# A change to a kernel

A Trainium2 kernel in raw Bass. Each change is traced through the code before it is run; then its result is given, and at the end why.

## The inputs

The reference program's inputs, by name, type and shape:

~~~text
x: float32 [128, 64, 128]
adj: float32 [128, 64, 64]
L0_gnn_W1: float32 [128, 64]
L0_gnn_b1: float32 [128]
L0_gnn_W2: float32 [128, 128]
L0_gnn_b2: float32 [128]
L0_gnn_Wa: float32 [128, 128]
L0_gnn_Wd1: float32 [128, 128]
L0_gnn_bd1: float32 [128]
L0_gnn_Wd2: float32 [128, 128]
L0_gnn_bd2: float32 [128]
L1_gnn_W: float32 [128, 128]
L1_gnn_b_lin: float32 [128]
L1_gnn_att_w1: float32 [128, 256]
L1_gnn_att_b1: float32 [128]
L1_gnn_att_w2: float32 [1, 128]
L1_gnn_att_b2: float32 [1]
L1_gnn_mlp_w1: float32 [128, 256]
L1_gnn_mlp_b1: float32 [128]
L1_gnn_mlp_w2: float32 [128, 128]
L1_gnn_mlp_b2: float32 [128]
L2_gnn_W: float32 [128, 128]
L2_gnn_b: float32 [128]
L3_gnn_W_msg: float32 [256, 128]
L3_gnn_W_upd: float32 [256, 128]
~~~

## The kernel

This version passes the check below. Parts that the changes do not touch are left out, as marked.

~~~python
from contextlib import ExitStack
import concourse.bass as bass
import numpy as np
from concourse import mybir
F32 = mybir.dt.float32
I32 = mybir.dt.int32
ALU = mybir.AluOpType
ACT = mybir.ActivationFunctionType
AX = mybir.AxisListType.X
P = 128
GRAPHS, NODES = 128, 64
NG = 64
CUTOFF = 5.0
TILES = GRAPHS // 2
PAIRS = NODES * NODES
BANK = 512
BLOCK = 16
BLOCKS = NODES // BLOCK
GT = 8
GROUPS = TILES // GT
GB = GT * P // BANK
CHAINS = 8 // (2 * GB)
# ... lines 23 to 29 stand in the diff
SMALL_SQ = 1.0 / 64
LN_EPS = 1e-5
class Chain:
    def __init__(self, nc, sem, name):
        self.nc, self.sem, self.done = nc, sem(name), 0
        self.signals = {kind: sem(name + "_" + kind) for kind in ("load", "late", "store", "side")}
# ... lines 36 to 38 left out
    def put(self, engine, emit, kind=None, at=0, first=None):
        at += self.done
        for s, count in [(self.sem, at)] * bool(at) + [(self.signals[k], n) for k, n in first]:
            engine.wait_ge(s, count)
        if kind is None:
            emit().then_inc(self.sem, 1)
        else:
            emit(self.signals[kind])
    def step(self, engine, emit):
        first, self.first = self.first, []
        if self.steps is None:
            self.put(engine, emit, first=first)
# ... lines 51 to 54 left out
    def beside(self, kind, engine, emit, signals):
        if self.steps is None:
            self.put(engine, emit, kind, first=self.first)
        else:
            self.steps.append((engine, emit, kind, self.count, self.first))
        self.signalled[kind] += signals
    def side(self, engine, emit, after=False):
        kept = self.first
        if after:
            self.through("side")
        self.beside("side", engine, lambda s: emit().then_inc(s, 1), 1)
        self.first = kept
    def transfer(self, kind, pairs):
        self.beside(kind, self.nc.sync, lambda s: [self.nc.sync.dma_start(dst, src).then_inc(s, 16)
                                                   for dst, src in pairs], 16 * len(pairs))
# ... lines 70 to 72 left out
        before = dict(self.signalled)
# ... lines 74 to 79 left out
def loop_together(turns, chains, body):
    for turn in range(turns):
        lists = [c.write(body, turn, n) for n, c in enumerate(chains)]
        for steps in zip(*lists):
            for c, (engine, emit, kind, at, first) in zip(chains, steps):
                c.put(engine, emit, kind, at, first)
# ... lines 86 to 89 left out
def build(nc, t, out):
    V, A, PE, GP, SP = nc.vector, nc.scalar, nc.tensor, nc.gpsimd, nc.sync
    ctx = ExitStack()
    with ctx:
        def sem(name):
            return ctx.enter_context(nc.semaphore(name))
        def sb(name, shape, dt=F32, where=ctx):
            return where.enter_context(nc.sbuf_tensor(name, shape, dt))
        def dram(name, shape):
            return nc.dram_tensor(name, shape, F32, kind="Internal").ap()
        PS = ctx.enter_context(nc.psum_tensor("PS", [P, 8, BANK], F32))
        def tiles(ap):
            return ap.rearrange("(t p) d -> p t d", p=P)
        x_in = tiles(t["x"].rearrange("b n d -> (b n) d"))
        x_out = tiles(out.rearrange("b n d -> (b n) d"))
        adj_pairs = t["adj"].rearrange("b i j -> b (i j)")
# ... lines 106 to 111 stand in the diff
        own_d = dram("own_d", [GRAPHS, BLOCKS, 2, BLOCK, P])
        att_d = dram("att_d", [GRAPHS * NODES, NODES])
        chains = [Chain(nc, sem, f"chain_{n}") for n in range(CHAINS)]
        cur = [chains[0], 0]
        def v(emit): cur[0].step(V, emit)
        def a(emit): cur[0].step(A, emit)
        def pe(emit): cur[0].step(PE, emit)
        def gp(emit): cur[0].step(GP, emit)
        def together(body):
            def one(turn, n):
                cur[0], cur[1] = chains[n], n
                body(turn * CHAINS + n, n)
            loop_together(GROUPS // CHAINS, chains, one)
            cur[0], cur[1] = chains[0], 0
            for c in chains:
                c.through("side")
                if c.signalled["store"]:
                    c.through("store")
                c.step(SP, lambda: SP.nop())
        def load(pairs):
            cur[0].transfer("load", pairs)
            cur[0].through("load")
        def store(pairs): cur[0].transfer("store", pairs)
        def stored(): cur[0].through("store")
        def beside(): cur[0].through("side")
        def const(name, shape):
            return sb(name, shape)
        W = {n: const("w_" + n, [P, P]) for n in
             ("WaT", "W2T", "Wd1T", "Wd2T", "WT", "Wm1LT", "Wm1RT", "Wm2T", "Wg", "Wmsg_s", "Wmsg_r", "Wub", "WsT", "WrT")}
        WrlT = const("WrlT", [P, 2 * P])
        W3 = const("W3", [P, 3 * P])
# ... lines 143 to 159 stand in the diff
                                    base=0, pattern=[[-1, P]], channel_multiplier=1))
        gp(lambda: GP.memset(ones[:], 1.0))
        gp(lambda: GP.memset(big[:, TILES * P:], 0.0))
        gp(lambda: GP.memset(w2sel[:], 0.0))
# ... lines 164 to 167 left out
        def across(ap):
            return ap.rearrange("(o n) -> o n", o=1).broadcast_to([P, ap.shape[0]])
        load([
            (W["WaT"][:], t["WaT"]), (W["W2T"][:], t["W2T"]), (W["Wd1T"][:], t["Wd1T"]),
            (W["Wd2T"][:], t["Wd2T"]), (W["WT"][:], t["WT"]), (W["Wm2T"][:], t["Wm2T"]),
            (W["Wm1LT"][:], t["Wm1T"][0:P, :]), (W["Wm1RT"][:], t["Wm1T"][P:2 * P, :]),
            (W["Wg"][:], t["L2_gnn_W"]),
            (W["Wmsg_s"][:], t["L3_gnn_W_msg"][0:P, :]), (W["Wmsg_r"][:], t["L3_gnn_W_msg"][P:2 * P, :]),
            (W["Wub"][:], t["L3_gnn_W_upd"][P:2 * P, :]), (W3[:, P:2 * P], t["L3_gnn_W_upd"][0:P, :]),
            (WrlT[:, 0:P], t["WattT"][P:2 * P, :]), (WrlT[:, P:2 * P], t["WattT"][0:P, :]),
            (W1two[0:NG, :], t["W1T"]), (W1two[NG:P, :], t["W1T"]),
            (cols["b1"][:], column(t["L0_gnn_b1"])), (cols["b2"][:], column(t["L0_gnn_b2"])),
            (cols["bd1"][:], column(t["L0_gnn_bd1"])), (cols["att_b1"][:], column(t["L1_gnn_att_b1"])),
            (cols["mlp_b1"][:], column(t["L1_gnn_mlp_b1"])),
            (cols["att_w2"][:], t["L1_gnn_att_w2"].rearrange("o p -> p o")),
            (cols["att_b2"][:], across(t["L1_gnn_att_b2"])),
            (rows["bd2"][:], across(t["L0_gnn_bd2"])), (rows["hb"][:], across(t["L1_gnn_b_lin"])),
            (rows["mlp_b2"][:], across(t["L1_gnn_mlp_b2"])), (rows["L2_b"][:], across(t["L2_gnn_b"])),
        ])
# ... lines 187 to 199 stand in the diff
        v(lambda: V.tensor_copy(W["WsT"][:], PS[:, 0, 0:P]))
        v(lambda: V.tensor_copy(W["WrT"][:], PS[:, 1, 0:P]))
        v(lambda: V.memset(tmpc[:], -LN2))
        pe(lambda: PE.matmul(PS[:, 2, 0:8], W["W2T"][:], tmpc[:], start=True, stop=True))
        v(lambda: V.tensor_tensor(cols["b2l"][:], cols["b2"][:], PS[:, 2, 0:1], ALU.add))
        pe(lambda: PE.matmul(PS[:, 0, 0:P], W["WsT"][:], W["Wub"][:], start=True, stop=True))
# ... lines 206 to 211 stand in the diff
            else:
                v(lambda: V.tensor_scalar(o, i, s1, s2, op0, op1))
        def tt(o, x, y, op):
            v(lambda: V.tensor_tensor(o, x, y, op))
        def stt(o, x, s, y, op0, op1):
            v(lambda: V.scalar_tensor_tensor(o, x, s, y, op0, op1))
        def recip(o, i):
            v(lambda: V.reciprocal(o, i))
        def act(o, i, f, scale=1.0, bias=0.0):
            a(lambda: A.activation(o, i, f, bias=bias, scale=scale))
        def rsum(o, i):
            v(lambda: V.tensor_reduce(o, i, AX, ALU.add))
        def series(o, q):
            ts(o, q, 1.0 / 11, ALU.mult)
            for d in (9, 7, 5, 3):
                stt(o, o, 1.0 / d, q, ALU.add, ALU.mult)
            ts(o, o, 1.0, ALU.add)
        def artanh_over(o, q, z, ratio, m, w):
            act(w, ratio, ACT.Ln)
            ts(m, z, 0.1, ALU.max)
            recip(m, m)
            stt(w, w, 0.5, m, ALU.mult, ALU.mult)
            series(o, q)
            tt(w, w, o, ALU.subtract)
            ts(m, q, SMALL_SQ, ALU.is_ge)
            tt(w, w, m, ALU.mult)
            tt(o, o, w, ALU.add)
        def artanh(o, z, q, ratio, m, w):
            ts(m, z, -1.0, ALU.mult, 1.0, ALU.add)
            recip(m, m)
            stt(ratio, z, 1.0, m, ALU.add, ALU.mult)
            tt(q, z, z, ALU.mult)
            artanh_over(o, q, z, ratio, m, w)
            tt(o, o, z, ALU.mult)
        with ExitStack() as c0:
            sq = sb("sq0", [P, P], where=c0)
            tt(sq[:], rows["hb"][:], rows["hb"][:], ALU.mult)
            rsum(tmpc[:, 0:1], sq[:])
            act(tmpc[:, 1:2], tmpc[:, 0:1], ACT.Sqrt)
            ts(tmpc[:, 1:2], tmpc[:, 1:2], MIN_NORM, ALU.max)
            recip(tmpc[:, 2:3], tmpc[:, 1:2])
            act(tmpc[:, 3:4], tmpc[:, 1:2], ACT.Tanh)
            ts(tmpc[:, 3:4], tmpc[:, 3:4], MAX_NORM, ALU.min)
            tt(tmpc[:, 3:4], tmpc[:, 3:4], tmpc[:, 2:3], ALU.mult)
# ... lines 256 to 261 stand in the diff
        def bc(col):
            return col.unsqueeze(2).broadcast_to([P, GT, P])
        def brow(row):
            return row[:].unsqueeze(1).broadcast_to([P, GT, P])
        def flat(buf):
            return buf[:].rearrange("p t d -> p (t d)")
        def S(n):
            return smalls[cur[1]][:, n, :]
        def place(n, width=P):
            first = (2 * cur[1] + n) * GB
# ... lines 272 to 291 stand in the diff
                    last = PE.transpose(to[:, k, :], SRC[:, k, :], ident[:])
                return last
# ... lines 294 to 303 stand in the diff
                for c in range(GB):
                    for n, (w, cols_of) in enumerate(parts):
                        last = PE.matmul(to[:, c * BANK:(c + 1) * BANK], w, cols_of(c),
                                         start=n == 0, stop=n == len(parts) - 1)
                return last
            if beside:
                cur[0].side(PE, go, after=True)
            else:
# ... lines 312 to 334 stand in the diff
            return [[sb(f"{n}{tag}{c}", [P, GT, width], where=where) for n in names] for c in range(CHAINS)]
        with ExitStack() as c1:
# ... lines 337 to 344 stand in the diff
                cur[0].side(A, lambda: A.activation(rf, sums, ACT.Copy), after=True)
            for c in chains:
                c.side(SP, lambda: SP.nop())
            for c in chains[1:]:
# ... lines 349 to 352 left out
        yT = sb("yT", [P, TILES * P])
        with ExitStack() as c2:
            filter_stage(nc, c2, PS, adj_pairs, adj_sq, rfT, yT, W1two, W["W2T"], cols)
        nc.all_engine_barrier()
        U = big[:, 0:TILES * NODES].rearrange("p (t j) -> p t j", j=NODES)
        VT = big[:, TILES * NODES:2 * TILES * NODES].rearrange("p (t j) -> p t j", j=NODES)
# ... lines 359 to 393 stand in the diff
                ts(S(6), S(6), MIN_NORM, ALU.max)
                ts(S(7), S(5), ONE_LESS, ALU.min)
                artanh(S(8), S(7), S(9), S(10), S(11), S(12))
                recip(S(13), S(5))
                recip(S(14), S(6))
                tt(S(8), S(8), S(13), ALU.mult)
                tt(S(8), S(8), S(6), ALU.mult)
                act(S(8), S(8), ACT.Tanh)
                ts(S(8), S(8), MAX_NORM, ALU.min)
# ... lines 403 to 410 stand in the diff
                ts(S(17), S(17), MIN_NORM, ALU.max)
# ... lines 412 to 432 stand in the diff
                tt(S(23), S(22), x2, ALU.add)
                tt(S(23), x2_1, S(23), ALU.subtract)
                tt(S(24), x2, x2, ALU.mult)
                tt(S(24), S(24), S(22), ALU.add)
                recip(S(24), S(24))
                tt(S(23), S(23), S(24), ALU.mult)
                tt(S(24), S(23), S(23), ALU.mult)
                tt(S(24), S(24), x2, ALU.mult)
                series(S(25), S(24))
                tt(S(25), S(25), S(23), ALU.mult)
                tt(S(25), S(25), x2_1, ALU.mult)
# ... lines 444 to 455 stand in the diff
                    for k in range(GT):
                        for b in range(2):
                            ri = slice(b * NODES, (b + 1) * NODES)
                            cj = slice(k * NODES, (k + 1) * NODES)
                            PE.matmul(PS[ri, first, cj], HT[:, k, ri], HT[:, k, ri], start=True, stop=True)
                            last = PE.matmul(PS[ri, first + 1, cj], ones[:], MX[:, k, ri], start=True, stop=True)
                    return last
                pe(dots)
                G = PS[:, first, 0:GT * NODES].rearrange("p (t j) -> p t j", j=NODES)
                Y2 = PS[:, first + 1, 0:GT * NODES].rearrange("p (t j) -> p t j", j=NODES)
                def of_i(col):
# ... lines 467 to 498 stand in the diff
        with ExitStack() as c4:
            attend_stage(nc, c4, PS, hw_d, own_d, att_d, U, VT, jmask, imask, w2sel, cols)
# ... lines 501 to 507 stand in the diff
            nc.all_engine_barrier()
            def two_blocks(buf):
# ... lines 510 to 535 stand in the diff
                act(ST[:], sup, ACT.Copy)
                side(UU[:], UU[:], brow(rows["mlp_b2"]), ALU.add)
                wide(1, [(W["Wm1LT"][:], half(SQ)), (W["Wm1RT"][:], half(ST))])
                act(flat(ST), columns(1), ACT.Silu, bias=cols["mlp_b1"][:])
# ... lines 540 to 550 stand in the diff
                recip(S(6), S(6))
                tt(S(6), S(6), S(5), ALU.mult)
                act(S(6), S(6), ACT.Tanh)
                recip(S(7), S(5))
# ... lines 555 to 577 stand in the diff
                ts(S(14), S(14), MAX_NORM, ALU.mult, 1.0, ALU.min)
                tt(S(15), S(13), S(14), ALU.mult)
                ts(S(15), S(15), MIN_NORM, ALU.max)
                ts(S(16), S(15), ONE_LESS, ALU.min)
                artanh(S(17), S(16), S(18), S(19), S(20), S(21))
# ... lines 583 to 629 stand in the diff
CHUNK = 1024
QUARTERS = PAIRS // CHUNK
N_CHUNKS = TILES * 2 * QUARTERS
HALF = PAIRS // 2
H_BUFS, GATE_BUFS, PR_BUFS = 6, 3, 2
# ... lines 635 to 638 left out
G_BUFS = 3
def filter_stage(nc, own, PS, adj_pairs, adj_sq, rfT, yT, W1two, W2T, cols):
    V, A, PE, GP, SP = nc.vector, nc.scalar, nc.tensor, nc.gpsimd, nc.sync
    def sem(name):
        return own.enter_context(nc.semaphore(name))
    def sb(name, shape):
        return own.enter_context(nc.sbuf_tensor(name, shape, F32))
    G = [sb(f"f_gauss{n}", [P, PAIRS]) for n in range(G_BUFS)]
    A2 = [[sb(f"f_sq{h}{b}", [P, HALF]) for b in range(2)] for h in range(2)]
    H = [sb(f"f_h{n}", [P, CHUNK]) for n in range(H_BUFS)]
# ... lines 649 to 660 left out
    def sp_program():
# ... lines 662 to 668 left out
        def load_squares(tile, h, b):
# ... lines 670 to 672 left out
            SP.dma_start(A2[h][b][:], row.broadcast_to([P, HALF])).then_inc(s_sq[h][b], 16)
# ... lines 674 to 681 left out
    def act_program():
        def half_of(tile, h):
            return G[tile % G_BUFS][:, h * HALF:(h + 1) * HALF]
        def squares(tile, h):
            if h == 0:
                A.wait_ge(s_adj[tile % G_BUFS], (tile // G_BUFS + 1) * 32)
            A.activation(half_of(tile, h), half_of(tile, h), ACT.Square, bias=cols["off"][:]).then_inc(s_diff, 1)
        def gauss(tile):
            for h in range(2):
                A.wait_ge(s_diff, 2 * tile + h + 1)
                A.activation(half_of(tile, h), half_of(tile, h), ACT.Exp, scale=COEFF).then_inc(s_gauss, 1)
# ... lines 693 to 695 left out
        for c in range(N_CHUNKS):
            tile, q, b = place(c)
            A.wait_ge(s_pre, c + 1)
            if c >= H_BUFS:
                A.wait_ge(s_post, c - H_BUFS + 1)
            A.activation(H[c % H_BUFS][:], pre(b), ACT.Softplus, bias=cols["b1"][:]).then_inc(s_ssp, 1)
# ... lines 702 to 706 left out
    def pe_program():
        def filters(tile, q):
            PE.wait_ge(s_gauss, 2 * tile + q // 2 + 1)
            if tile or q:
                PE.wait_ge(s_ssp, tile * 8 + 2 * q)
            for n in range(2):
                for b in range(2):
                    r = slice(b * NG, (b + 1) * NG)
                    last = PE.matmul(PS[:, 2 * b + n, :], W1two[r, :],
                                     G[tile % G_BUFS][r, q * CHUNK + n * BANK:q * CHUNK + (n + 1) * BANK],
                                     start=True, stop=True)
                    if n == 1:
                        last.then_inc(s_pre, 1)
        def messages(c):
            PE.wait_ge(s_ssp, c + 1)
            if c >= 2:
                PE.wait_ge(s_prod, c - 1)
            for n in range(2):
                last = PE.matmul(PS[:, 4 + 2 * (c % 2) + n, :], W2T[:], H[c % H_BUFS][:, n * BANK:(n + 1) * BANK],
                                 start=True, stop=True)
            last.then_inc(s_post, 1)
# ... lines 728 to 740 left out
    def gp_program():
        for c in range(N_CHUNKS):
# ... lines 743 to 749 left out
            squares = A2[h][b][:, (q % 2) * CHUNK:(q % 2 + 1) * CHUNK]
            GP.tensor_tensor(by_pair(GATE[c % GATE_BUFS][:]), rf, by_pair(squares), ALU.mult).then_inc(s_gate, 1)
    def dve_program():
        def total(c):
            tile, q, b = place(c)
            first = tile * P + b * NODES + q * (CHUNK // NODES)
            V.wait_ge(s_prod, c + 1)
            V.tensor_reduce(yT[:, first:first + CHUNK // NODES], by_pair(PR[c % PR_BUFS][:]), AX,
                            ALU.add).then_inc(s_sum, 1)
        for c in range(N_CHUNKS):
            V.wait_ge(s_post, c + 1)
            V.wait_ge(s_gate, c + 1)
            if c >= PR_BUFS:
                V.wait_ge(s_sum, c - PR_BUFS + 1)
            V.scalar_tensor_tensor(PR[c % PR_BUFS][:], post(c), cols["b2l"][:], GATE[c % GATE_BUFS][:],
                                   ALU.add, ALU.mult).then_inc(s_prod, 1)
# ... lines 766 to 773 left out
DT = 8
# ... lines 775 to 778 left out
def attend_stage(nc, own, PS, hw_d, own_d, att_d, U, VT, jmask, imask, w2sel, cols):
    V, A, PE, GP, SP = nc.vector, nc.scalar, nc.tensor, nc.gpsimd, nc.sync
    def sem(name):
        return own.enter_context(nc.semaphore(name))
    def sb(name, shape):
        return own.enter_context(nc.sbuf_tensor(name, shape, F32))
    HW = [sb(f"a_hw{n}", [P, P]) for n in range(2)]
    OWN = [sb(f"a_own{n}", [P, BLOCKS, P]) for n in range(2)]
    USRC = sb("a_u", [P, TILES, BLOCKS, NODES // 2])
    VD = [sb(f"a_vd{n}", [P, TILE_PAIRS]) for n in range(2)]
    UD = [sb(f"a_ud{n}", [P, TILE_PAIRS]) for n in range(2)]
    SI = [sb(f"a_silu{n}", [P, CHUNK]) for n in range(SI_BUFS)]
    ATT = [sb(f"a_att{n}", [P, BANK]) for n in range(2)]
    Z = 7
# ... lines 793 to 801 left out
    def sp_program():
# ... lines 803 to 810 left out
        def load_rows(tile):
            before(SP, s_pair, (tile - 1) * 8)
            n = tile % 2
            SP.dma_start(HW[n][:], hw_d[tile * P:(tile + 1) * P, :]).then_inc(s_rows[n], 16)
# ... lines 815 to 817 left out
        def store_att(g):
            SP.wait_ge(s_tanh, g + 1)
            for c in range(4):
                b, j = c // 2, c % 2
                for i in range(BLOCKS):
                    rows = 32 * c + DT * i
# ... lines 824 to 849 left out
    def dve_program():
        for tile in range(TILES):
# ... lines 852 to 854 left out
            V.tensor_tensor(VD[n][:].rearrange("p (i m) -> p i m", m=32),
                            VT[:, tile, :].unsqueeze(2).broadcast_to(shape),
                            jmask[:].unsqueeze(1).broadcast_to(shape), ALU.mult).then_inc(s_vd, 1)
    def pe_program():
        def bank(s, c):
            return PS[:, 2 * ((2 * s + c // 2) % SLOTS) + c % 2, :]
        def inputs(s):
            n = s // 4 % 2
            if s % 4 == 0:
                tile = s // 4
                PE.wait_ge(s_rows[n], (tile // 2 + 1) * 5 * 16)
                PE.wait_ge(s_vd, tile + 1)
                PE.wait_ge(s_ud, tile + 1)
# ... lines 868 to 873 left out
            for c in range(4):
                r = rows_of(c)
                last = PE.matmul(bank(s, c), OWN[n][r, s % BLOCKS, :], UD[n][r, part], start=False, stop=True)
                if c % 2:
                    last.then_inc(s_pair, 1)
        def dots(s):
# ... lines 880 to 883 left out
            PE.wait_ge(s_silu, 2 * s + 2)
            for c in range(4):
                last = PE.matmul(PS[32 * c:32 * c + 32, Z, :], w2sel[:, 32 - lane:64 - lane],
                                 SI[(2 * s + c // 2) % SI_BUFS][:, c % 2 * BANK:(c % 2 + 1) * BANK],
                                 start=head, stop=True, skip_group_check=True)
            last.then_inc(s_dot, 1)
# ... lines 890 to 894 left out
    def act_program():
        def attention(g):
            A.wait_ge(s_dot, (g + 1) * 4 * DT)
            before(A, s_out[g % 2], g // 2 * 16 * 16)
            A.activation(ATT[g % 2][:], PS[:, Z, :], ACT.Tanh, scale=0.5, bias=cols["att_b2"][:]).then_inc(s_tanh, 1)
        for p in range(2 * SETS):
            slot = 2 * (p % SLOTS)
            A.wait_ge(s_pair, p + 1)
            before(A, s_dot, (p - SI_BUFS) // 2 + 1)
            A.activation(SI[p % SI_BUFS][:], PS[:, slot:slot + 2, :].rearrange("p b n -> p (b n)"), ACT.Silu,
                         bias=cols["att_b1"][:]).then_inc(s_silu, 1)
# ... lines 906 to 936 left out
~~~

## The check

Each version is built for the chip and then run in the instruction-level simulator with its race detector on. The run must end, and the outputs must be finite and agree with the reference within bounds. A version can fail by a data race, a semaphore race, a deadlock, NaN or inf, wrong values, a read of memory that it has not written, or a refusal by the build. The simulator fills memory that was never written with NaN and refuses most reads of bytes that still belong to an earlier tile. The race detector takes semaphore waits and drains, with what follows from them, as order. Queue order serves between TensorE's matmuls and transposes, except in the row-tile case below; on another engine it does not order a compute instruction's write after an earlier compute instruction's read, whatever the distance. It also counts as data races, when nothing orders them, two engines on one PSUM bank and 32-partition quadrant, reads included; two matmuls from different row tiles of one tiling mode into one bank and quadrant; and two Pool instructions in which different Q7 cores both read or both write the same 16 partitions, the cores being counted from each operand's start partition. A wait on an engine's compute instruction covers its earlier compute instructions. Most reads of SBUF or PSUM bytes last written under another tensor's name are refused, padding included.

## Change 1, to the kernel above

~~~diff
--- before.py
+++ after.py
@@ -23,7 +23,6 @@
 LN2 = float(np.log(2.0))
 OFFSETS = np.linspace(0.0, CUTOFF, NG, dtype=np.float32)
 COEFF = float(np.float32(-0.5) / ((OFFSETS[1] - OFFSETS[0]) * (OFFSETS[1] - OFFSETS[0])))
-EXP_CAP = 2.0 ** 60
 MIN_NORM = 1e-15
 MAX_NORM = 1.0 - 0.004
 ONE_LESS = 1.0 - 1e-7
@@ -106,6 +105,7 @@
         adj_rows = tiles(t["adj"].rearrange("b i j -> (b i) j"))
         adjT_rows = tiles(t["adjT"].rearrange("b j i -> (b j) i"))
         adj_sq = dram("adj_sq", [GRAPHS, PAIRS])
+        xc_d = dram("xc_d", [GRAPHS * NODES, P])
         x1_d = dram("x1_d", [GRAPHS * NODES, P])
         h_d = dram("h_d", [GRAPHS * NODES, P])
         hw_d = dram("hw_d", [GRAPHS * NODES, P])
@@ -143,17 +143,18 @@
         W1two = const("W1two", [P, P])
         w2sel = const("w2sel", [P, 64])
         cols = {n: const("c_" + n, [P, 1]) for n in
-                ("b1", "b2", "b2l", "bd1", "bd1l", "att_b1", "mlp_b1", "att_w2", "att_b2", "off", "hb2")}
+                ("b1", "b2", "b2l", "bd1", "att_b1", "mlp_b1", "att_w2", "att_b2", "off", "hb2", "wd2m", "bd2m", "wh")}
         rows = {n: const("r_" + n, [P, P]) for n in ("bd2", "hb", "mlp_b2", "L2_b")}
         ident = const("ident", [P, P])
+        same = const("same", [P, NODES])
         ones = const("ones", [P, NODES])
         big = sb("big", [P, TILES * P + NODES])
         rfT = big
         x2_all = const("x2_all", [P, TILES])
+        mean_all = const("mean_all", [P, TILES])
         cs_all = const("cs_all", [P, TILES])
         smalls = [const(f"small{n}", [P, 30, GT]) for n in range(CHAINS)]
         tmpc = const("tmpc", [P, 8])
-        half_col = const("half_col", [P, 1])
         off_i = sb("off_i", [P, 1], I32)
         gp(lambda: GP.memset(ident[:], 0.0))
         gp(lambda: GP.affine_select(out=ident[:], in_=ident[:], compare_op=ALU.not_equal, fill=1.0,
@@ -187,13 +188,13 @@
         jmask, imask = const("jmask", [P, P // 4]), const("imask", [P, BLOCK])
         v(lambda: V.tensor_reduce(jmask[:], ident[:].rearrange("p (b j) -> p j b", b=4), AX, ALU.add))
         v(lambda: V.tensor_reduce(imask[:], ident[:].rearrange("p (b i) -> p i b", i=BLOCK), AX, ALU.add))
+        v(lambda: V.tensor_tensor(same[:], ident[:, 0:NODES], ident[:, NODES:P], ALU.add))
         early = ExitStack()
         ad = sb("ad", [P, PAIRS], where=early)
         chains[0].transfer("late", [(ad[:], adj_pairs)])
         v(lambda: V.tensor_copy(w2sel[:, 32:33], cols["att_w2"][:]))
         v(lambda: V.tensor_copy(cols["off"][:], off_i[:]))
         v(lambda: V.tensor_scalar(cols["off"][:], cols["off"][:], -CUTOFF, 1.0 / (NG - 1), ALU.mult, ALU.mult))
-        v(lambda: V.tensor_scalar(cols["bd1l"][:], cols["bd1"][:], -LN2, None, ALU.add))
         v(lambda: V.tensor_scalar(cols["att_b2"][:], cols["att_b2"][:], 0.5, None, ALU.mult))
         pe(lambda: PE.transpose(PS[:, 0, 0:P], W["Wmsg_s"][:], ident[:]))
         pe(lambda: PE.transpose(PS[:, 1, 0:P], W["Wmsg_r"][:], ident[:]))
@@ -206,6 +207,9 @@
         pe(lambda: PE.matmul(PS[:, 1, 0:P], W["WrT"][:], W["Wub"][:], start=True, stop=True))
         v(lambda: V.tensor_copy(W3[:, 0:P], PS[:, 0, 0:P]))
         v(lambda: V.tensor_copy(W3[:, 2 * P:3 * P], PS[:, 1, 0:P]))
+        v(lambda: V.memset(W["WsT"][:], -LN2))
+        pe(lambda: PE.matmul(PS[:, 3, 0:P], W["WsT"][:], W["Wd2T"][:], start=True, stop=True))
+        v(lambda: V.tensor_tensor(rows["bd2"][:], rows["bd2"][:], PS[:, 3, 0:P], ALU.add))
         def ts(o, i, s1, op0, s2=None, op1=None):
             if op1 is None:
                 v(lambda: V.tensor_scalar(o, i, s1, None, op0))
@@ -256,6 +260,12 @@
             ts(rows["hb"][:], rows["hb"][:], tmpc[:, 3:4], ALU.mult)
             tt(sq[:], rows["hb"][:], rows["hb"][:], ALU.mult)
             rsum(cols["hb2"][:], sq[:])
+            tt(sq[:], W["WT"][:], rows["hb"][:], ALU.mult)
+            rsum(cols["wh"][:], sq[:])
+            for mean, full in ((cols["wd2m"], W["Wd2T"]), (cols["bd2m"], rows["bd2"])):
+                rsum(mean[:], full[:])
+                ts(mean[:], mean[:], 1.0 / P, ALU.mult)
+                ts(full[:], full[:], mean[:], ALU.subtract)
             chains[0].through("late")
             tt(ad[:], ad[:], ad[:], ALU.mult)
             store([(adj_sq, ad[:])])
@@ -272,20 +282,29 @@
             return PS[:, first:first + GB * width // P, :].rearrange("p b (t d) -> p (b t) d", d=width)
         def columns(n):
             return place(n).rearrange("p t d -> p (t d)")
-        def norm_relu(X, XC, SQ, H, extra=None, read_beside=False):
+        def centred(X, XC):
             rsum(S(0), X[:])
             ts(S(0), S(0), 1.0 / P, ALU.mult)
             tt(XC[:], X[:], bc(S(0)), ALU.subtract)
-            squares(S(1), XC, SQ)
-            ts(S(1), S(1), 1.0 / P, ALU.mult, LN_EPS, ALU.add)
-            act(S(1), S(1), ACT.Sqrt)
-            recip(S(1), S(1))
-            if extra is not None:
-                tt(S(1), S(1), extra, ALU.mult)
-            if read_beside:
-                beside()
-            stt(H[:], XC[:], 0.0, bc(S(1)), ALU.max, ALU.mult)
-        def turn_tiles(SRC, n, DST, beside=False):
+        def over_deviation(o, sums):
+            ts(o, sums, 1.0 / P, ALU.mult, LN_EPS, ALU.add)
+            act(o, o, ACT.Sqrt)
+            recip(o, o)
+        def each_tile(emit):
+            v(lambda: [emit(k) for k in range(GT)][-1])
+        def dot_rows(o, x, y, out, least=None):
+            s, op = (1.0, ALU.mult) if least is None else (least, ALU.max)
+            each_tile(lambda k: V.scalar_tensor_tensor(out[:, k, :], x[:, k, :], s, y[:, k, :], op, ALU.mult,
+                                                       accum_out=o[:, k:k + 1]))
+        def scaled_sum(out, x, scale, y, sums=None):
+            each_tile(lambda k: V.scalar_tensor_tensor(out[:, k, :], x[:, k, :], scale[:, k:k + 1], y[:, k, :],
+                                                       ALU.mult, ALU.add,
+                                                       accum_out=None if sums is None else sums[:, k:k + 1]))
+        def spread(o, X, SQ, mean):
+            minus = mean
+            a(lambda: [A.activation(SQ[:, k, :], X[:, k, :], ACT.Square, bias=minus[:, k:k + 1],
+                                    accum_out=o[:, k:k + 1]) for k in range(GT)][-1])
+        def turn_tiles(SRC, n, DST, beside=False, f=ACT.Copy):
             to = place(n)
             def go():
                 for k in range(GT):
@@ -294,10 +313,10 @@
             if beside:
                 copy, sums = flat(DST), columns(n)
                 cur[0].side(PE, go, after=True)
-                cur[0].side(A, lambda: A.activation(copy, sums, ACT.Copy), after=True)
+                cur[0].side(A, lambda: A.activation(copy, sums, f), after=True)
                 return
             pe(go)
-            act(flat(DST), columns(n), ACT.Copy)
+            act(flat(DST), columns(n), f)
         def wide(at, parts, beside=False):
             to = columns(at)
             def go():
@@ -312,23 +331,16 @@
                 pe(go)
         def half(buf):
             return lambda c: flat(buf)[:, c * BANK:(c + 1) * BANK]
-        def per_tile(n, lhs, rhs, width=P):
+        def per_tile(n, lhs, rhs, width=P, more=None):
             region = place(n, width)
             def go():
                 for k in range(GT):
                     last = PE.matmul(region[:, k, :], lhs(k), rhs(k), start=True, stop=True)
+                    if more is not None:
+                        last = PE.matmul(more[0][:, k:k + 1], lhs(k), more[1], start=True, stop=True)
                 return last
             pe(go)
             return region
-        def ssp(o, i, bias, bias_l):
-            act(o, i, ACT.Exp, bias=bias)
-            ts(o, o, EXP_CAP, ALU.min)
-            act(o, o, ACT.Ln, scale=0.5, bias=half_col[:])
-            stt(o, i, bias_l, o, ALU.add, ALU.max)
-        v(lambda: V.memset(half_col[:], 0.5))
-        def squares(o, X, SQ):
-            act(SQ[:], X[:], ACT.Square)
-            rsum(o, SQ[:])
         def side(o, x, y, op):
             cur[0].side(GP, lambda: GP.tensor_tensor(o, x, y, op))
         def buffers(names, tag, where, width=P):
@@ -337,8 +349,16 @@
             bufs = buffers(("X", "XC", "SQ", "H", "HT"), "1", c1)
             def prepare(g, n):
                 X, XC, SQ, H, HT = bufs[n]
-                load([(X[:], x_in[:, bass.ds(g * GT, GT), :])])
-                norm_relu(X, XC, SQ, H, read_beside=True)
+                nodes = bass.ds(g * GT, GT)
+                stored()
+                load([(X[:], x_in[:, nodes, :])])
+                centred(X, XC)
+                v(lambda: V.tensor_copy(mean_all[:, nodes], smalls[n][:, 0, :]))
+                store([(tiles(xc_d)[:, nodes, :], XC[:])])
+                dot_rows(S(1), XC, XC, SQ)
+                over_deviation(S(1), S(1))
+                beside()
+                stt(H[:], XC[:], 0.0, bc(S(1)), ALU.max, ALU.mult)
                 turn_tiles(H, 0, HT, beside=True)
                 wide(1, [(W["WaT"][:], half(HT))], beside=True)
                 rf, sums = rfT[:, bass.ds(g * (GT * P), GT * P)], columns(1)
@@ -359,35 +379,40 @@
         VP = sb("VP", [P, TILES, NODES])
         with ExitStack() as c3:
             bufs = buffers(("X", "XC", "SQ", "H", "HT", "MX"), "3", c3)
-            pair_bufs = buffers(("y2", "a1", "den", "n1", "q", "z", "m", "w", "T", "oy"), "q", c3, NODES)
+            pair_bufs = buffers(("y2", "a1", "den", "n1", "q", "z", "m", "w", "T", "oy", "oy2", "om"), "q", c3, NODES)
             def own_rows(u, b, i):
                 return own_d.rearrange("(t b) i u n d -> b i u n t d", b=2)[b, i, u]
             def between(g, n):
                 X, XC, SQ, H, HT, MX = bufs[n]
-                y2, a1, den, n1, q, z, m, w, T, oy = (x[:] for x in pair_bufs[n])
+                y2, a1, den, n1, q, z, m, w, T, oy, oy2, om = (x[:] for x in pair_bufs[n])
                 nodes = bass.ds(g * GT, GT)
+                spare = PS[:, 2 * GB * cur[1], 0:GT]
                 stored()
-                cur[0].transfer("late", [(X[:], x_in[:, nodes, :])])
+                cur[0].transfer("late", [(X[:], tiles(xc_d)[:, nodes, :])])
                 to = columns(0)
                 pe(lambda: [PE.matmul(to[:, c * BANK:(c + 1) * BANK], W["Wd1T"][:],
                                       yT[:, bass.ds(g * (GT * P) + c * BANK, BANK)],
                                       start=True, stop=True) for c in range(GB)][-1])
-                ssp(flat(HT), columns(0), cols["bd1"][:], cols["bd1l"][:])
+                act(flat(HT), columns(0), ACT.Softplus, bias=cols["bd1"][:])
                 cur[0].through("late")
                 side(X[:], X[:], brow(rows["bd2"]), ALU.add)
-                y3 = per_tile(1, lambda k: HT[:, k, :], lambda k: W["Wd2T"][:])
-                beside()
-                tt(X[:], y3, X[:], ALU.add)
-                store([(tiles(x1_d)[:, nodes, :], X[:])])
-                norm_relu(X, XC, SQ, H)
-                side(SQ[:], H[:], H[:], ALU.mult)
-                turn_tiles(H, 0, HT)
-                mx = per_tile(1, lambda k: HT[:, k, :], lambda k: W["WT"][:])
+                y3 = per_tile(1, lambda k: HT[:, k, :], lambda k: W["Wd2T"][:], more=(spare, cols["wd2m"][:]))
+                beside()
+                tt(XC[:], y3, X[:], ALU.add)
+                v(lambda: V.scalar_tensor_tensor(mean_all[:, nodes], spare, cols["bd2m"][:], mean_all[:, nodes],
+                                                 ALU.add, ALU.add))
+                store([(tiles(x1_d)[:, nodes, :], XC[:])])
+                turn_tiles(XC, 0, HT, f=ACT.Relu)
+                mx = per_tile(1, lambda k: HT[:, k, :], lambda k: W["WT"][:], more=(spare, cols["wh"][:]))
                 act(MX[:], mx, ACT.Copy)
-                beside()
-                rsum(S(2), SQ[:])
-                side(XC[:], MX[:], brow(rows["hb"]), ALU.mult)
-                squares(S(3), MX, SQ)
+                dot_rows(S(1), XC, XC, SQ)
+                over_deviation(S(1), S(1))
+                dot_rows(S(2), XC, XC, SQ, least=0.0)
+                dot_rows(S(3), MX, MX, SQ)
+                tt(S(4), spare, S(1), ALU.mult)
+                tt(S(0), S(1), S(1), ALU.mult)
+                tt(S(2), S(2), S(0), ALU.mult)
+                tt(S(3), S(3), S(0), ALU.mult)
                 act(S(5), S(2), ACT.Sqrt)
                 act(S(6), S(3), ACT.Sqrt)
                 ts(S(5), S(5), MIN_NORM, ALU.max)
@@ -403,8 +428,6 @@
                 tt(S(8), S(8), S(14), ALU.mult)
                 tt(S(15), S(8), S(8), ALU.mult)
                 tt(S(15), S(15), S(3), ALU.mult)
-                beside()
-                rsum(S(4), XC[:])
                 tt(S(16), S(8), S(4), ALU.mult)
                 ts(S(16), S(16), 2.0, ALU.mult, 1.0, ALU.add)
                 stt(S(17), S(15), cols["hb2"][:], S(16), ALU.mult, ALU.add)
@@ -412,21 +435,29 @@
                 recip(S(17), S(17))
                 ts(S(15), S(15), -1.0, ALU.mult, 1.0, ALU.add)
                 tt(S(15), S(15), S(17), ALU.mult)
-                side(SQ[:], brow(rows["hb"]), bc(S(15)), ALU.mult)
                 stt(S(16), S(16), cols["hb2"][:], S(8), ALU.add, ALU.mult)
                 tt(S(16), S(16), S(17), ALU.mult)
-                tt(H[:], MX[:], bc(S(16)), ALU.mult)
-                beside()
-                tt(H[:], H[:], SQ[:], ALU.add)
-                squares(S(18), H, SQ)
+                tt(S(18), S(16), S(3), ALU.mult)
+                tt(S(22), S(15), S(4), ALU.mult)
+                stt(S(18), S(22), 2.0, S(18), ALU.mult, ALU.add)
+                tt(S(18), S(18), S(16), ALU.mult)
+                tt(S(22), S(15), S(15), ALU.mult)
+                stt(S(18), S(22), cols["hb2"][:], S(18), ALU.mult, ALU.add)
+                ts(S(18), S(18), 0.0, ALU.max)
                 act(S(19), S(18), ACT.Sqrt)
                 ts(S(19), S(19), MIN_NORM, ALU.max)
                 recip(S(19), S(19))
                 ts(S(19), S(19), MAX_NORM, ALU.mult, 1.0, ALU.min)
-                tt(H[:], H[:], bc(S(19)), ALU.mult)
+                tt(S(15), S(15), S(19), ALU.mult)
+                side(SQ[:], brow(rows["hb"]), bc(S(15)), ALU.mult)
+                tt(S(16), S(16), S(19), ALU.mult)
+                tt(S(16), S(16), S(1), ALU.mult)
+                x2, x2_1 = S(20), S(21)
+                tt(S(19), S(19), S(19), ALU.mult)
+                tt(x2, S(18), S(19), ALU.mult)
+                beside()
+                scaled_sum(H, MX, S(16), SQ)
                 turn_tiles(H, 0, HT, beside=True)
-                squares(S(20), H, SQ)
-                x2, x2_1 = S(20), S(21)
                 v(lambda: V.tensor_copy(x2_all[:, nodes], x2))
                 ts(x2_1, x2, -1.0, ALU.mult, 1.0, ALU.add)
                 ts(S(22), x2, -2.0, ALU.mult, 1.0, ALU.add)
@@ -444,12 +475,6 @@
                 cs = S(25)
                 v(lambda: V.tensor_copy(cs_all[:, nodes], cs))
                 beside()
-                r = per_tile(0, lambda k: HT[:, k, :], lambda k: WrlT[:], 2 * P)
-                act(XC[:], r[:, :, 0:P], ACT.Copy)
-                tt(SQ[:], r[:, :, P:2 * P], bc(cs), ALU.mult)
-                store([(tiles(h_d)[:, nodes, :], H[:]), (tiles(hw_d)[:, nodes, :], XC[:])]
-                      + [(own_rows(u, b, i)[:, nodes, :], buf[b * NODES + i * BLOCK:b * NODES + (i + 1) * BLOCK])
-                         for u, buf in enumerate((XC, SQ)) for b in range(2) for i in range(BLOCKS)])
                 act(MX[:], HT[:], ACT.Square)
                 first = 2 * GB * cur[1]
                 def dots():
@@ -467,32 +492,41 @@
                     return col.unsqueeze(2).broadcast_to([P, GT, NODES])
                 act(y2, Y2, ACT.Copy)
                 side(den, y2, of_i(x2), ALU.mult)
-                ts(oy, y2, -1.0, ALU.mult, 1.0, ALU.add)
+                act(a1, G, ACT.Copy, scale=-2.0, bias=1.0)
+                side(n1, a1, y2, ALU.add)
+                act(oy, Y2, ACT.Copy, scale=-1.0, bias=1.0)
                 side(m, oy, of_i(x2_1), ALU.mult)
-                ts(a1, G, -2.0, ALU.mult, 1.0, ALU.add)
-                stt(q, G, -2.0, y2, ALU.mult, ALU.add)
-                tt(q, q, of_i(x2), ALU.add)
+                r = per_tile(0, lambda k: HT[:, k, :], lambda k: WrlT[:], 2 * P)
+                act(XC[:], r[:, :, 0:P], ACT.Copy)
+                tt(SQ[:], r[:, :, P:2 * P], bc(cs), ALU.mult)
+                store([(tiles(h_d)[:, nodes, :], H[:]), (tiles(hw_d)[:, nodes, :], XC[:])]
+                      + [(own_rows(u, b, i)[:, nodes, :], buf[b * NODES + i * BLOCK:b * NODES + (i + 1) * BLOCK])
+                         for u, buf in enumerate((XC, SQ)) for b in range(2) for i in range(BLOCKS)])
                 beside()
                 tt(den, den, a1, ALU.add)
-                side(n1, a1, y2, ALU.add)
                 ts(den, den, MIN_NORM, ALU.max)
-                tt(T, den, m, ALU.mult)
-                recip(T, T)
-                beside()
-                tt(a1, T, m, ALU.mult)
-                stt(q, q, 0.0, a1, ALU.max, ALU.mult)
-                side(oy, oy, oy, ALU.mult)
+                side(oy2, oy, oy, ALU.mult)
+                recip(den, den)
+                tt(q, n1, of_i(x2_1), ALU.subtract)
+                side(om, m, den, ALU.mult)
+                stt(q, q, 0.0, den, ALU.max, ALU.mult)
                 act(z, q, ACT.Sqrt)
-                tt(m, T, den, ALU.mult)
-                tt(m, m, den, ALU.mult)
-                stt(w, z, 1.0, m, ALU.add, ALU.mult)
-                stt(w, z, 1.0, w, ALU.add, ALU.mult)
-                artanh_over(T, q, z, w, m, w)
-                tt(T, T, a1, ALU.mult)
-                beside()
-                tt(VT[:, nodes, :], oy, T, ALU.mult)
+                act(w, z, ACT.Ln, bias=1.0)
+                beside()
+                act(om, om, ACT.Ln)
+                ts(z, z, 0.1, ALU.max)
+                recip(z, z)
+                stt(w, om, -0.5, w, ALU.mult, ALU.add)
+                tt(w, w, z, ALU.mult)
+                series(T, q)
+                tt(w, w, T, ALU.subtract)
+                ts(m, q, SMALL_SQ, ALU.is_ge)
+                tt(w, w, m, ALU.mult)
+                tt(T, T, w, ALU.add)
+                tt(T, T, den, ALU.mult)
+                side(VT[:, nodes, :], oy2, T, ALU.mult)
                 tt(m, T, of_i(x2_1), ALU.mult)
-                tt(VP[:, nodes, :], m, of_i(x2_1), ALU.mult)
+                side(VP[:, nodes, :], m, of_i(x2_1), ALU.mult)
                 stt(U[:, nodes, :], m, -1.0, n1, ALU.mult, ALU.mult)
             together(between)
         nc.all_engine_barrier()
@@ -501,7 +535,7 @@
         nc.all_engine_barrier()
         with ExitStack() as c5:
             bufs = buffers(("X", "XC", "SQ", "H", "ST", "UU", "AV", "AB", "ABT"), "5", c5)
-            pair_bufs = buffers(("at", "am"), "p", c5, NODES)
+            pair_bufs = buffers(("at", "am", "tm", "dg"), "p", c5, NODES)
             for c in range(CHAINS):
                 for buf in bufs[c][-3:]:
                     v(lambda buf=buf: V.memset(buf[:], 0.0))
@@ -510,26 +544,28 @@
                 return [(slice(0, NODES), buf[0:NODES, :, 0:NODES]), (slice(NODES, P), buf[NODES:P, :, NODES:P])]
             def finish(g, n):
                 X, XC, SQ, H, ST, UU, AV, AB, ABT = bufs[n]
-                at, am = pair_bufs[n]
+                at, am, tm, dg = pair_bufs[n]
                 nodes = bass.ds(g * GT, GT)
                 cur[0].transfer("load", [(at[:], tiles(att_d)[:, nodes, :]), (am[:], adj_rows[:, nodes, :]),
-                                         (H[:], tiles(h_d)[:, nodes, :])])
+                                         (tm[:], adjT_rows[:, nodes, :]), (H[:], tiles(h_d)[:, nodes, :])])
                 stored()
                 cur[0].transfer("late", [(X[:], tiles(x1_d)[:, nodes, :])]
                                 + [(blk, adj_rows[r, nodes, :]) for r, blk in two_blocks(AB)]
                                 + [(blk, adjT_rows[r, nodes, :]) for r, blk in two_blocks(ABT)])
                 cur[0].through("load")
-                ts(at[:], at[:], 0.5, ALU.mult, 0.5, ALU.add)
                 side(UU[:], H[:], bc(cs_all[:, nodes]), ALU.mult)
                 turn_tiles(UU, 1, SQ, beside=True)
+                ts(at[:], at[:], 0.5, ALU.mult, 0.5, ALU.add)
+                rsum(S(25), am[:])
                 tt(am[:], am[:], at[:], ALU.mult)
                 tt(at[:], am[:], U[:, nodes, :], ALU.mult)
                 rsum(S(0), at[:])
+                side(dg[:], same[:].unsqueeze(1).broadcast_to([P, GT, NODES]),
+                     S(0).unsqueeze(2).broadcast_to([P, GT, NODES]), ALU.mult)
+                tt(am[:], am[:], VP[:, nodes, :], ALU.mult)
+                beside()
                 for r, blk in two_blocks(AV):
-                    tt(blk, am[r, :, :], VP[r, nodes, :], ALU.mult)
-                small = smalls[cur[1]]
-                v(lambda: [V.scalar_tensor_tensor(AV[:, k, :], ident[:], small[:, 0, k:k + 1], AV[:, k, :],
-                                                  ALU.mult, ALU.add) for k in range(GT)][-1])
+                    tt(blk, am[r, :, :], dg[r, :, :], ALU.add)
                 turn_tiles(AV, 0, XC)
                 beside()
                 sup = per_tile(1, lambda k: H[:, k, :], lambda k: XC[:, k, :])
@@ -540,11 +576,10 @@
                 z2 = per_tile(0, lambda k: ST[:, k, :], lambda k: W["Wm2T"][:])
                 beside()
                 tt(UU[:], z2, UU[:], ALU.add)
-                side(XC[:], H[:], UU[:], ALU.mult)
-                squares(S(1), UU, SQ)
-                x2 = S(3)
-                v(lambda: V.tensor_copy(x2, x2_all[:, nodes]))
-                ts(S(4), S(3), -1.0, ALU.mult, 1.0, ALU.add)
+                dot_rows(S(1), UU, UU, SQ)
+                dot_rows(S(2), H, UU, SQ)
+                x2 = x2_all[:, nodes]
+                ts(S(4), x2, -1.0, ALU.mult, 1.0, ALU.add)
                 act(S(5), S(1), ACT.Sqrt)
                 ts(S(5), S(5), MIN_NORM, ALU.max)
                 ts(S(6), S(4), MIN_NORM, ALU.max)
@@ -555,23 +590,24 @@
                 tt(S(6), S(6), S(7), ALU.mult)
                 tt(S(8), S(6), S(6), ALU.mult)
                 tt(S(8), S(8), S(1), ALU.mult)
-                beside()
-                rsum(S(2), XC[:])
                 tt(S(9), S(6), S(2), ALU.mult)
                 ts(S(9), S(9), 2.0, ALU.mult, 1.0, ALU.add)
-                tt(S(10), S(8), S(3), ALU.mult)
+                tt(S(10), S(8), x2, ALU.mult)
                 tt(S(10), S(10), S(9), ALU.add)
                 ts(S(10), S(10), MIN_NORM, ALU.max)
                 recip(S(10), S(10))
                 tt(S(4), S(4), S(6), ALU.mult)
                 tt(S(4), S(4), S(10), ALU.mult)
-                side(UU[:], UU[:], bc(S(4)), ALU.mult)
                 tt(S(9), S(9), S(8), ALU.add)
                 tt(S(9), S(9), S(10), ALU.mult)
-                tt(H[:], H[:], bc(S(9)), ALU.mult)
-                beside()
-                tt(H[:], H[:], UU[:], ALU.add)
-                squares(S(11), H, SQ)
+                tt(S(11), S(9), x2, ALU.mult)
+                tt(S(12), S(4), S(2), ALU.mult)
+                stt(S(11), S(12), 2.0, S(11), ALU.mult, ALU.add)
+                tt(S(11), S(11), S(9), ALU.mult)
+                tt(S(12), S(4), S(4), ALU.mult)
+                tt(S(12), S(12), S(1), ALU.mult)
+                tt(S(11), S(11), S(12), ALU.add)
+                ts(S(11), S(11), 0.0, ALU.max)
                 act(S(12), S(11), ACT.Sqrt)
                 ts(S(13), S(12), MIN_NORM, ALU.max)
                 recip(S(14), S(13))
@@ -583,47 +619,59 @@
                 recip(S(15), S(15))
                 tt(S(17), S(17), S(15), ALU.mult)
                 tt(S(17), S(17), S(14), ALU.mult)
-                tt(H[:], H[:], bc(S(17)), ALU.mult)
+                tt(S(4), S(4), S(17), ALU.mult)
+                side(UU[:], UU[:], bc(S(4)), ALU.mult)
+                tt(S(9), S(9), S(17), ALU.mult)
+                beside()
+                scaled_sum(H, H, S(9), UU)
                 act(H[:], H[:], ACT.Silu)
-                squares(S(22), H, SQ)
+                dot_rows(S(22), H, H, SQ)
                 act(S(23), S(22), ACT.Sqrt)
                 ts(S(23), S(23), MIN_NORM, ALU.max)
                 recip(S(24), S(23))
                 act(S(23), S(23), ACT.Tanh)
                 ts(S(23), S(23), MAX_NORM, ALU.min)
                 tt(S(23), S(23), S(24), ALU.mult)
-                tt(H[:], H[:], bc(S(23)), ALU.mult)
                 cur[0].through("late")
-                tt(X[:], X[:], H[:], ALU.add)
-                rsum(S(25), AB[:])
+                scaled_sum(X, H, S(23), X, sums=S(0))
+                ts(S(0), S(0), -1.0 / P, ALU.mult)
+                spread(S(1), X, SQ, S(0))
+                over_deviation(S(1), S(1))
                 ts(S(25), S(25), 1e-8, ALU.add)
                 act(S(25), S(25), ACT.Sqrt)
                 recip(S(25), S(25))
-                norm_relu(X, XC, SQ, H, extra=S(25))
+                tt(S(1), S(1), S(25), ALU.mult)
+                tt(S(0), S(0), S(1), ALU.mult)
+                small = smalls[cur[1]]
+                a(lambda: [A.activation(H[:, k, :], X[:, k, :], ACT.Relu, scale=small[:, 1, k:k + 1],
+                                        bias=small[:, 0, k:k + 1]) for k in range(GT)][-1])
                 side(X[:], X[:], brow(rows["L2_b"]), ALU.add)
                 sup = per_tile(0, lambda k: H[:, k, :], lambda k: ABT[:, k, :])
                 act(ST[:], sup, ACT.Copy)
                 y = per_tile(1, lambda k: ST[:, k, :], lambda k: W["Wg"][:])
-                tt(SQ[:], y, bc(S(25)), ALU.mult)
-                beside()
-                tt(X[:], X[:], SQ[:], ALU.add)
-                norm_relu(X, XC, SQ, H)
+                beside()
+                scaled_sum(X, y, S(25), X, sums=S(0))
+                ts(S(0), S(0), -1.0 / P, ALU.mult)
+                spread(S(1), X, SQ, S(0))
+                over_deviation(S(1), S(1))
+                tt(S(0), S(0), S(1), ALU.mult)
+                a(lambda: [A.activation(H[:, k, :], X[:, k, :], ACT.Relu, scale=small[:, 1, k:k + 1],
+                                        bias=small[:, 0, k:k + 1]) for k in range(GT)][-1])
+                side(X[:], X[:], bc(mean_all[:, nodes]), ALU.add)
                 turn_tiles(H, 0, UU)
-                rsum(S(26), ABT[:])
+                rsum(S(26), tm[:])
                 ts(S(27), S(26), 0.0, ALU.is_gt)
                 ts(S(26), S(26), 1.0, ALU.max)
                 recip(S(26), S(26))
                 tt(S(26), S(26), S(27), ALU.mult)
                 y = per_tile(0, lambda k: UU[:, k, :], lambda k: W3[:, 0:2 * P], 2 * P)
                 act(XC[:], y[:, :, 0:P], ACT.Copy)
+                beside()
                 tt(X[:], y[:, :, P:2 * P], X[:], ALU.add)
                 y = per_tile(0, lambda k: UU[:, k, :], lambda k: W3[:, 2 * P:3 * P])
-                tt(SQ[:], y, bc(S(27)), ALU.mult)
-                side(X[:], X[:], SQ[:], ALU.add)
+                scaled_sum(X, y, S(27), X)
                 y = per_tile(1, lambda k: AB[:, k, :], lambda k: XC[:, k, :])
-                tt(H[:], y, bc(S(26)), ALU.mult)
-                beside()
-                tt(X[:], X[:], H[:], ALU.add)
+                scaled_sum(X, y, S(26), X)
                 store([(x_out[:, nodes, :], X[:])])
             together(finish)
         nc.all_engine_barrier()
~~~

### Trace

1. The hunks in order:
- Constants: `EXP_CAP` goes.
- DRAM: `xc_d` [8192, 128] is added.
- Tensors: `wd2m`, `bd2m`, `wh`, `same`, `mean_all` are added; `bd1l` and `half_col` go.
- Setup: `same` comes from `ident`. `W["WsT"]` is refilled with -LN2 and used with PSUM bank 3 to fold a term into `rows["bd2"]`.
- c0: `wh`, `wd2m`, `bd2m` are computed, and `Wd2T` and `bd2` are centred.
- Helpers: `centred`, `over_deviation`, `dot_rows`, `scaled_sum`, `spread` are new; `turn_tiles` gains `f`, `per_tile` gains `more`.
- `prepare`: stores XC to `xc_d` and fills `mean_all`.
- `between`: loads X from `xc_d`, sums into XC, stores XC to `x1_d`, uses `spare`, and moves the `r` block and the pair arithmetic.
- `finish`: adds `tm` and `dg`, moves the side work and uses fused sums.

2. Setup. Does the `WsT` refill collide with an earlier reader? The earlier reader is the matmul into bank 0. Two V copies into W3 follow, then `V.memset(W["WsT"][:], -LN2)`. Each is a `step`, and `put` waits for the chain semaphore at the count of all earlier steps. The new matmul gives -LN2 times the column sums of `Wd2T`, before `Wd2T` is centred in c0. This matches dropping the -LN2 from the activation, now `ACT.Softplus`. The order is closed by `engine.wait_ge(s, count)`.

3. Centring. `rsum(mean, full)` then `ts(full, full, mean, subtract)` takes the row mean off `Wd2T` and off `bd2`. XC becomes the centred x1, and `mean_all` receives old mean + `spare` + `bd2m`. `wh[k]` is the sum of WT[k, d] times the scaled `hb[d]`, so its product with relu(XC) gives the unscaled dot. `S(4) = spare * S(1)` restores the scale, and S(2), S(3) are multiplied by S(1) squared. The values agree.

4. PSUM `spare`. GB = 2 and CHAINS = 2. Chain 0: `place(0)` is banks 0, 1 and `place(1)` banks 2, 3. Chain 1: banks 4, 5 and 6, 7. `spare = PS[:, 2 * GB * cur[1], 0:GT]` is in bank 0 or 4. At its first write, `columns(0)` has been read by the Softplus step. At its second, the Relu copy of `place(0)` is done. `tt(S(4), spare, S(1))` precedes `turn_tiles(H, 0, HT, beside=True)`, whose PE side waits for the chain's count. Every `more` matmul has start=True and nothing accumulates, so clearing has_written bits in the bank costs nothing. The other chain has other banks.

5. `prepare`, XC to `xc_d`. Can the next turn overwrite XC during the store? The turn opens with `stored()`, and the `load` carries that wait; `centred` writes XC afterwards. Within a turn, `dot_rows(S(1), XC, XC, SQ)` writes SQ and the `stt` writes H. XC is only read after its store. The reads of `xc_d` in c3 follow `c.through("store")` and the SP nop in `together`. This closes.

6. `between`, XC to `x1_d`. The same question is put to the new line `store([(tiles(x1_d)[:, nodes, :], XC[:])])`. It goes through `transfer`, which calls `beside("store", SP, ...)`. The DMA increments only `signals["store"]` by 16, never the chain semaphore. Later steps therefore do not wait for it unless `through("store")` comes first. Before the change the stored buffer was X, which nothing wrote until the next turn's late load after `stored()`.
Accesses to XC after the store, turn 0, chain 0:
- `turn_tiles(XC, 0, HT, f=ACT.Relu)` reads.
- `dot_rows(S(1), XC, XC, SQ)` and `dot_rows(S(2), ...)` read.
- `act(XC[:], r[:, :, 0:P], ACT.Copy)` writes XC.
Between store and write the waits are chain counts and `beside()`, which is `through("side")`. No `stored()` stands there; the only one is at the top of the turn, before this store was issued. Does anything else imply DMA completion? The second store on SP comes after the write, and issue order there would prove nothing. The Trainium skill's page on DMA bandwidth and descriptors says that only the full completion count shows that a DMA has finished. The ACT write of XC is thus unordered with the DMA's read of XC.

7. Do the unseen lines change this? Lines 51 to 54, 70 to 72 and 74 to 79 are left out. Explicit `stored()` calls and `through` show the store wait being requested by hand, and the printed `put` waits only for `at` and `first`. No printed line adds one. The race recurs in every one of the 4 turns of each chain. Many instructions lie between, so timing would likely hide it, but a race detector counts waits and not distance.

8. Pair arithmetic. om = (1-y2)(1-x2)/den = 1-q, and w = ln(1+z) - 0.5 ln(om) is artanh z. q = n1 - x2_1 is x2 + y2 - 2G. The multiplication by 1/den replaces `a1`. The sides on VT and VP read T, m, oy2, S(21); the next turn reaches a `beside()` before any of these is rewritten. This closes.

9. `finish`, the side semaphore. Take base b. `side(UU)` on GP makes b+1. The PE side of `turn_tiles(UU, 1, SQ, beside=True)` waits for b+1 and makes b+2. The A side waits for b+2. `self.first = kept` then drops these waits from the chain. Five V steps follow, then `side(dg[:], ...)` on GP, waiting only for the chain count. Its increment can make b+2 while PE is still transposing, so A's wait can be met by PE or by `dg`. That is a semaphore race, in a later stage. It rests on `through` replacing the list rather than mutating it, which is left out.

10. `finish`, the rest. `dg` holds S(0) on the diagonal of `same`, and `AV` off-block parts stay zero from the memset. `rsum(am)` before the multiplication equals the old `AB` sum. `tm` is loaded with `at`. `scaled_sum(H, H, ...)` is in place tile by tile. Space: c3 grows by 8 KiB and stands near 192 KiB of about 208, which fits.

11. Weighing. Two faults remain. The unordered DMA read of XC against the ACT copy into XC is in stage 3, is met in its first turn, and holds on every schedule for a detector that works by waits. The side semaphore race comes in stage 5 and depends on a hidden line. The forecast is a data race on XC in `between`.

Verdict before the run: it fails with a data race (chance of passing: 5 in 100).

### Result

The version failed with a data race.

~~~text
RaceCondition: Single-core race (core 0)
WRITE(XC30) without proper synchronization with prior op READ(XC30) that updates chain_0_store to 96, but this WRITE only waited on chain_0_store >= 80. The prior op is SDMA packets on HWDGE queue of SP (qSPDynamicHW) engines 0,1,2,3,4,5,6,7,8,9,10,11,12,13,14,15 (#432 on engine 0).
Prior Instruction I-11569 :  SP DMACopy wait:S[chain_0]>=90 out=[dt.float32@x1_d_set:[[128, 128], [16384, 8], [1, 128]]] in=[dt.float32@XC30_set:[[1024, 128], [128, 8], [1, 128]]] queue=qSPDynamicHW mode=Copy oob_is_err=True cce_op=AluOpType.bypass single_packet=False ant_dge_precooked=True  update:S[chain_0_store]+=16
Current Instruction I-12191 : ACT Activation wait:S[chain_0]>=189 out=[dt.float32@XC30_set:[[1024, 128], [1, 1024]]] in=[dt.float32@PS_set:[[4096, 128], [256, 8], [1, 128]], 0, 1, 0] func=ActivationFunctionType.Copy  update:S[chain_0]++1
~~~

## Trying a fix

Step 6 found this fault: the DMA I-11569 reads XC30 for `x1_d` and raises chain_0_store to 96, while `act(XC[:], r[:, :, 0:P], ACT.Copy)`, I-12191, has waited only for 80. A `stored()` before that write supplies it. Step 9's `dg` slip is mended by `beside()` before `rsum(S(0), at[:])`.

~~~diff
--- before.py
+++ after.py
@@ -498,4 +498,5 @@
                 side(m, oy, of_i(x2_1), ALU.mult)
                 r = per_tile(0, lambda k: HT[:, k, :], lambda k: WrlT[:], 2 * P)
+                stored()
                 act(XC[:], r[:, :, 0:P], ACT.Copy)
                 tt(SQ[:], r[:, :, P:2 * P], bc(cs), ALU.mult)
@@ -560,4 +561,5 @@
                 tt(am[:], am[:], at[:], ALU.mult)
                 tt(at[:], am[:], U[:, nodes, :], ALU.mult)
+                beside()
                 rsum(S(0), at[:])
                 side(dg[:], same[:].unsqueeze(1).broadcast_to([P, GT, NODES]),
~~~

The ACT copy now waits for the full count of the `x1_d` store, and the later stores follow it through the chain. In `finish`, V waits for the three side signals before `S(0)`, so the increment by `dg` comes after them. No step, signal or buffer is added, so counts and space stay. Likely `through` adds its wait to the next step. The stage `finish` has not run yet, so a hidden fault there is the main risk. Chance of passing: 85 in 100.

The patched version passed the check.

The run confirms that the patched version meets the bounds and raises no race; it was not run on a chip. The wait before the ACT copy cures the fault shown. The `beside()` in `finish` was not tested alone, so its need is not proven. The overlap of `rsum(S(0), at[:])`, `dg` and the `VP` product with the UU transpose and its copy is given up. How `through` adds its wait stays a guess.

## Why change 1 failed

A compute engine may overwrite a buffer that a DMA reads only once it is ordered after that DMA's read, as by a wait on that DMA's full completion count, its own or one that its other waits follow; the rule rests on the Trainium skill's DMA page. Before the change the stored buffer was X, which nothing wrote until the next turn's load, after `stored()`. A chip has the same hazard: the many chain steps in between do not order it.

The trace in hindsight. The forecast was right, and step 6 decided it. Step 7 left open whether unprinted lines add a store wait; the message settles that they do not.

Step 9's second fault was not reached by the failing run, and its premise about `through` stayed on left-out lines. By the printed order it is likely real: the increment by `dg` came after neither A's wait nor PE's increment, which that wait counts. In the patched version the `beside()` before `rsum(S(0), at[:])` puts it after both.

To carry over. When a change makes an asynchronous store read a different buffer, list the later writes to that buffer by compute engines, in this turn and in later ones, and find a wait on the store's full count before each one, directly or through other waits. A wait on a compute step covers the DMA's read only if that step itself was ordered after that read, as by such a wait.
